# A change to a kernel

A Trainium2 kernel in raw Bass. Each change is traced through the code before it is run; then its result is given, and at the end why.

## The inputs

The reference program's inputs, by name, type and shape:

~~~text
L0_attn_x: float32 [8, 1024, 256]
L0_attn_Wq: float32 [256, 128]
L0_attn_Wk: float32 [256, 128]
L0_attn_Wv: float32 [256, 256]
L0_attn_Wg: float32 [256, 256]
L0_attn_Wgk1: float32 [256, 16]
L0_attn_Wgk2: float32 [16, 128]
L0_attn_bgk2: float32 [128]
L0_attn_Wout: float32 [256, 256]
L0_attn_rms_w: float32 [64]
L0_ffn_ln1_w: float32 [256]
L0_ffn_ln2_w: float32 [256]
L0_ffn_wq: float32 [256, 256]
L0_ffn_wk: float32 [256, 256]
L0_ffn_wv: float32 [256, 256]
L0_ffn_wo: float32 [256, 256]
L0_ffn_gate_w: float32 [8, 256]
L0_ffn_w1: float32 [8, 512, 256]
L0_ffn_w2: float32 [8, 256, 512]
L0_ffn_w3: float32 [8, 512, 256]
~~~

## The kernel

This version passes the check below. Parts that the changes do not touch are left out, as marked.

~~~python
from contextlib import ExitStack
import concourse.bass as bass
from concourse import mybir
def stage_semaphore(nc, stage, name):
    sem = nc.alloc_semaphore(name)
    stage.semaphores.append(sem)
    return sem
class Stage(ExitStack):
    def __init__(self, nc):
        super().__init__()
        self.nc, self.semaphores = nc, []
    def __exit__(self, *error):
# ... lines 13 to 17 left out
def gla_and_projections(nc, ctx, x, Wq, Wk, Wv, Wg, Wgk1, Wgk2, bgk2, Wout, rms_w,
                        ln1_w, wq, wk, wv, x1_d, norm, qk_d, v_d, pair0, n_batches=8):
    P, D, T = 128, 256, 4
# ... lines 21 to 27 left out
    def sb(name, shape, dt=f32):
        return ctx.enter_context(nc.sbuf_tensor("a_" + name, shape, dt))
# ... lines 30 to 36 left out
    ident, ones = sb("ident", [P, P]), sb("ones", [P, P])
# ... lines 38 to 54 left out
    S = sb("S", [P, NC + 1, DV])
# ... lines 56 to 87 left out
    def _(sp):
# ... lines 89 to 95 left out
        for h in range(3):
            sp.dma_start(xin[:, h], x_v[h]).then_inc(s[f"x_in{h}"], 16)
        for dst, src in loads:
            sp.dma_start(dst, src).then_inc(s["w_in"], 16)
# ... lines 100 to 113 left out
        def store_sum(h):
# ... lines 115 to 118 left out
            if h + 3 < N:
                sp.dma_start(xin[:, h % 3], x_v[h + 3]).then_inc(s[f"x_in{h % 3}"], 16)
        def load_first_pair():
# ... lines 122 to 125 left out
            for h in range(2):
                for tile, parts in zip((pair0.qst, pair0.kst), pair0.rows(0, qk_d, h)):
                    for j, src in enumerate(parts):
                        sp.dma_start(tile[64 * h + 16 * j:64 * h + 16 * j + 16, :].bitcast(f32), src).then_inc(s["pair0_in"], 16)
# ... lines 130 to 143 left out
    def _(act):
        A = nc.scalar
        def input(f):
# ... lines 147 to 149 left out
            A.copy(xT[:], p_f[:, 0:2]).then_inc(s["xT_done"], 1)
# ... lines 151 to 155 left out
        def outputs(h):
            if not 0 <= h < N:
                return
            A.copy(o_s[:].rearrange("p t d -> p (t d)"), p_g[:, 0:2].rearrange("p a c -> p (a c)")).then_inc(s["o_s_done"], 1)
# ... lines 160 to 168 left out
        def q_k(f):
# ... lines 170 to 172 left out
            A.copy(q_s[:], p_f[:, 0, :]).then_inc(s["q_done"], 1)
            act.wait_ge(s["k_ps"], f + 1)
            A.copy(k_s[:], p_f[:, 1, :]).then_inc(s["k_done"], 1)
        def values_and_gate(f, tiles):
            if not 0 <= f < N:
                return
            for t in tiles:
                act.wait_ge(s["vg_ps"], f * T + (t + 1))
                A.copy(V[:, t], p_f[:, VG_BANK[t], 0:D])
                A.activation(G[f % 2][:, t], p_f[:, VG_BANK[t], D:2 * D], ACT.Silu).then_inc(s["vg_taken"], 1)
# ... lines 183 to 196 left out
        def keys(f):
# ... lines 198 to 200 left out
            A.copy(khat[:], p_f[:, 3].rearrange("p (t c) -> p t c", t=T)).then_inc(s["khat_done"], 1)
# ... lines 202 to 207 left out
        def states(f, part):
# ... lines 209 to 212 left out
            act.wait_ge(s["S_step"], f * NC + 8 * part + 7)
# ... lines 214 to 216 left out
        def rounded(h, j):
# ... lines 218 to 222 left out
            A.copy(hi[:, j], p_g[:, j]).then_inc(s["hi_done"], 1)
# ... lines 224 to 253 left out
    def _(dve):
        V_ = nc.vector
# ... lines 256 to 261 left out
        def statistics(f):
            if not 0 <= f < N:
                return
            dve.wait_ge(s[f"x_in{f % 3}"], f // 3 * 16 + 16)
# ... lines 266 to 279 left out
        def input_low(f):
# ... lines 281 to 283 left out
            V_.tensor_tensor(xTl[:], p_f[:, 0:2], xT[:].bitcast(f32), ALU.subtract).then_inc(s["xTl_done"], 1)
# ... lines 285 to 289 left out
        def gate_minimum(f):
# ... lines 291 to 293 left out
            V_.tensor_scalar(zm[:], p_f[:, 2, :], bgk_s[:, 0:1], 0.0, ALU.add, ALU.min).then_inc(s["zm_done"], 1)
        def outputs(h):
# ... lines 296 to 300 left out
            V_.tensor_tensor(ov, ov, rs[:].rearrange("p (a o) -> p a o", o=1).to_broadcast([P, T * H, DV]), ALU.mult).then_inc(s["on_done"], 1)
            dve.wait_ge(s["on_done"], h + 1)
            dve.wait_ge(s["vg_taken"], h * T + T)
            V_.tensor_tensor(o_s[:], o_s[:], G[h % 2][:], ALU.mult).then_inc(s["og_done"], 1)
        def gates(f):
# ... lines 306 to 309 left out
            V_.tensor_tensor(zm[:], zm[:], za[:], ALU.subtract).then_inc(s["g0"], 1)
            dve.wait_ge(s["g0"], f + 1)
            V_.tensor_scalar(zm[:], zm[:], 1.0 / 16.0, -3.0, ALU.mult, ALU.max).then_inc(s["g1"], 1)
        def running_sums(f):
# ... lines 314 to 316 left out
            V_.tensor_tensor_scan(cum[:], keep[:], zm[:], 0.0, ALU.mult, ALU.add).then_inc(s["cum_done"], 1)
# ... lines 318 to 321 left out
            V_.tensor_tensor(tail[:].rearrange("p (c j) -> p c j", j=C),
                             cc[:, :, C - 1:C].to_broadcast([P, NC, C]), cc, ALU.subtract).then_inc(s["tail_done"], 1)
        def layer_sum(h):
# ... lines 325 to 329 left out
            V_.tensor_tensor(x1[:], p_g[:, 0:2].rearrange("p a (e c) -> p (a e) c", e=2), xin[:, h % 3], ALU.add).then_inc(s["x1_done"], 1)
# ... lines 331 to 338 left out
        def decayed(f):
# ... lines 340 to 345 left out
            V_.tensor_tensor(qt[:], q_s[:], e_in[:], ALU.mult).then_inc(s["qtkt"], 1)
# ... lines 347 to 361 left out
        def attention_input_low(h):
            if not 0 <= h < N:
                return
            for k in range(2):
                dve.wait_ge(s["xrT_done"], 2 * h + (k + 1))
                V_.scalar_tensor_tensor(xrTl[:, k], p_g[:, 2 + k], ln1w_s[:, k:k + 1], xrT[:, k].bitcast(f32), ALU.mult, ALU.subtract).then_inc(s["xrTl_done"], 1)
# ... lines 368 to 373 left out
        def states(f):
# ... lines 375 to 385 left out
            for c in range(NC):
# ... lines 387 to 390 left out
                V_.scalar_tensor_tensor(S[:, c + 1], S[:, c], decay[:, c:c + 1], p_f[:, c % 4, (c // 4) * DV:(c // 4 + 1) * DV],
                                        ALU.mult, ALU.add).then_inc(s["S_step"], 1)
        def rests(h, parts):
            if not 0 <= h < N:
                return
            for j in parts:
                dve.wait_ge(s["hi_done"], 4 * h + j + 1)
                V_.tensor_tensor(lo[:, j], p_g[:, j], hi[:, j].bitcast(f32), ALU.subtract).then_inc(s["lo_done"], 1)
        statistics(0)
        normalise(0)
        for j in range(3):
# ... lines 402 to 405 left out
            V_.tensor_tensor(out[1], p_g[:, j], out[0].bitcast(f32), ALU.subtract).then_inc(s["wT_done"], 1)
# ... lines 407 to 413 left out
        V_.tensor_tensor(W_f[1][:], front_raw, W_f[0][:].bitcast(f32), ALU.subtract).then_inc(s["front_done"], 1)
# ... lines 415 to 435 left out
    def _(pool):
# ... lines 437 to 446 left out
        def front_root(f):
# ... lines 448 to 450 left out
            g.tensor_scalar(rstd[:], mv[:, :, 1], EPS, None, ALU.add).then_inc(s["rstd_eps"], 1)
            pool.wait_ge(s["rstd_eps"], f + 1)
            g.tensor_tensor(rstd[:], rstd[:], mhalf[:, 0:T], ALU.pow).then_inc(s["rstd_done"], 1)
        def output_roots(h):
# ... lines 455 to 457 left out
            g.tensor_scalar(rs[:], ss[:], EPS, None, ALU.add).then_inc(s["rs_eps"], 1)
            pool.wait_ge(s["rs_eps"], h + 1)
            g.tensor_tensor(rs[:], rs[:], mhalf[:], ALU.pow).then_inc(s["rs_done"], 1)
        def key_tails(f):
# ... lines 462 to 465 left out
            g.tensor_tensor(kh[:], k_s[:], e_tail[:], ALU.mult).then_inc(s["kh_done"], 1)
        def input_roots(h):
# ... lines 468 to 471 left out
            g.tensor_scalar(roots[:, 0], mvb[:, :, 1], EPS, None, ALU.add).then_inc(s["roots_eps"], 1)
# ... lines 473 to 475 left out
        def queries(f):
# ... lines 477 to 480 left out
            g.tensor_tensor(qh[:], q_s[:], e_cum[:], ALU.mult).then_inc(s["qh_done"], 1)
# ... lines 482 to 496 left out
    def _(pe):
        mm, tr = nc.tensor.matmul, nc.tensor.transpose
# ... lines 499 to 514 left out
        def product(out, wide, x, w, low_ready=None):
            terms = [(0, 0, 0), (0, 0, 1), (0, 1, 0), (0, 1, 1), (1, 0, 0), (1, 0, 1)]
            for i, (px, pw, k) in enumerate(terms):
                if i == 4 and low_ready:
                    pe.wait_ge(*low_ready)
                a, b = (x(px, k), w(pw, k)) if wide else (w(pw, k), x(px, k))
                last = mm(out, a, b, start=(i == 0), stop=(i == 5))
            return last
        def transposes(dst, src, done, each=False):
# ... lines 524 to 544 left out
        def values_and_gate(f, t):
# ... lines 546 to 549 left out
            product(p_f[:, VG_BANK[t], :], True, lambda part, k: (xT, xTl)[part][:, k, t * P:(t + 1) * P],
                    lambda part, k: W_f[part][:, k, COLUMNS["vg"]]).then_inc(s["vg_ps"], 1)
# ... lines 552 to 668 left out
def softmax_attention(nc, ctx, qk_d, v_d, o_d, rd_d, x1_d, wo, gate_w, ln2_w, pair0, ahead, n_batches=8):
    P, N, KT = 128, 1024, 8
# ... lines 671 to 680 left out
    def sb(name, shape, dt=f32):
        return ctx.enter_context(nc.sbuf_tensor("b_" + name, shape, dt))
# ... lines 683 to 688 left out
    ident = sb("ident", [P, P])
# ... lines 690 to 723 left out
    def _(sp):
# ... lines 725 to 745 left out
        def load_weights():
            sp.dma_start(ahead.wo_raw[:], wo.rearrange("(k p) n -> p k n", p=P)).then_inc(s["ahead_w"], 16)
            sp.dma_start(ahead.gw_raw[:], gate_w).then_inc(s["ahead_w"], 16)
            with nc.allow_non_contiguous_dma("256 weights, once"):
                sp.dma_start(ahead.ln2[:], ln2_w.rearrange("(k p) -> p k", p=P)).then_inc(s["ahead_w"], 16)
# ... lines 751 to 781 left out
        for half in range(2):
# ... lines 783 to 790 left out
    def _(act):
# ... lines 792 to 794 left out
        def evacuate(n, half):
            act.wait_ge(s["pv_done"], n * KT + 2)
            act.wait_ge(s["o_free"], n + 1)
            nc.scalar.copy(oT[half][:], p_o[:]).then_inc(s["oT_done"], 1)
# ... lines 799 to 814 left out
    def _(pool):
# ... lines 816 to 819 left out
        g.memset(ident[:], 0.0).then_inc(s["ident0"], 1)
        pool.wait_ge(s["ident0"], 1)
        g.affine_select(out=ident[:], in_=ident[:], compare_op=ALU.not_equal, fill=1.0, base=0, pattern=[[-1, P]], channel_multiplier=1).then_inc(s["id"], 1)
# ... lines 823 to 826 left out
        g.memset(ahead.ident[:], 0.0).then_inc(s["ahead_id0"], 1)
        g.iota(head_i[:], [[1, 16], [0, 16]], base=0, channel_multiplier=-1).then_inc(s["ahead_n"], 1)
        pool.wait_ge(s["ahead_id0"], 1)
        g.affine_select(out=ahead.ident[:], in_=ahead.ident[:], compare_op=ALU.not_equal, fill=1.0, base=0, pattern=[[-1, P]], channel_multiplier=1).then_inc(s["ahead_id"], 1)
        pool.wait_ge(s["ahead_id"], 1)
        def split(pair, half):
# ... lines 833 to 837 left out
            g.tensor_tensor(hl[:, :, 1], mxq[half][:], hl[:, :, 0].bitcast(f32), ALU.subtract).then_inc(s["hl_done"], 1)
# ... lines 839 to 851 left out
    def _(dve):
        V_ = nc.vector
# ... lines 854 to 879 left out
        V_.tensor_tensor(den_part[1][:], den[:], den_part[0][:].bitcast(f32), ALU.subtract).then_inc(s["den_done"], 1)
    @block.tensor
    def _(pe):
        mm, tr = nc.tensor.matmul, nc.tensor.transpose
        def max_half(pair, r, half):
# ... lines 885 to 888 left out
            mm(p_m[j % 2][:, kh * 512:(kh + 1) * 512], qst[r][rows(h), qt * P:(qt + 1) * P], kst[r][rows(h), kh * 512:(kh + 1) * 512], start=True, stop=True).then_inc(s["m_ps"], 1)
        def max_transpose(pair, bank):
# ... lines 891 to 893 left out
            tr(p_e[bank][0:32, 0:P], hl[:].rearrange("p h k c -> p (h k c)").bitcast(f32), ident[:]).then_inc(s["mT_ps"], 1)
# ... lines 895 to 917 left out
        for half in range(2 * LEAD):
# ... lines 919 to 922 left out
        for part in range(2):
            for g in range(4):
                mm(p_o[32 * g:32 * g + 32, part * 256:part * 256 + 256], vst[RING - 1][:, 0, 0, :], probs[BUFS - 2][:, 0:256], start=(part == 0), stop=False, skip_group_check=True)
        def body(pair, i, r, more1, more, more3):
            pe.wait_ge(s[f"m_in{r}"], i * 32 + 32)
            def scores(e):
                kt, h, a, u = e // 4, e % 4 // 2, e % 2, slot(e) if more1 else e
                pe.wait_ge(s["e_done"], pair * SLOTS + (u + 1))
                mm(p_e[u % EB][:], kst[r][rows(h), kt * P:(kt + 1) * P], qst[r][rows(h), a * 512:(a + 1) * 512], start=True, stop=True).then_inc(s["e_ps"], 1)
# ... lines 932 to 955 left out
        for part in range(2):
            values(PAIRS * KT - 1, part)
class ProjectionTiles:
    def __init__(self, nc, ctx, ident):
        P, D, HT = 128, 256, 512
        f32, f32r = mybir.dt.float32, mybir.dt.float32r
        def sb(name, shape, dt=f32):
            return ctx.enter_context(nc.sbuf_tensor("c_" + name, shape, dt))
        self.wo_raw, self.gw_raw, self.ln2 = sb("wo_raw", [P, 2, D]), sb("gw_raw", [8, D]), sb("ln2", [P, 2])
        self.ident, self.heads = ident, sb("heads", [32, 2, P], f32r)
# ... lines 966 to 973 left out
def output_projection_and_gate(nc, ctx, ahead, o_d, rd_d, x1_d, norm, out_d, xg_d, ones_r, lower_r, slots, counts, w1, w3, w2, raw, n_batches=8):
    P, D, T, NE = 128, 256, 4, 8
# ... lines 976 to 979 left out
    def sb(name, shape, dt=f32):
        return ctx.enter_context(nc.sbuf_tensor("c_" + name, shape, dt))
    wo_raw, gw_raw, ln2, ident, heads, oin, rd, x1 = ahead.wo_raw, ahead.gw_raw, ahead.ln2, ahead.ident, ahead.heads, ahead.oin, ahead.rd, ahead.x1
# ... lines 983 to 991 left out
    NT = 2 * n_batches * T
    REGION = NT * P
    C = 2 * T
    i32 = mybir.dt.int32
# ... lines 996 to 1017 left out
    def _(sp):
# ... lines 1019 to 1027 left out
            sp.dma_start(sums[:, a], o_v[n_batches - 1, a, :, 16, :].rearrange("g (c j) -> g c j", c=8)).then_inc(s["sums_in"], 16)
        def body(n, half, b, b_next, before, after):
            if n + 2 < N:
                sp.wait_ge(s["oT_done"], n + 1)
                load_output(half, b + 1)
                load_inverses(half, b + 1)
            if after:
                sp.wait_ge(s["in_free"], n + 2)
# ... lines 1036 to 1042 stand in the diff
        g = nc.gpsimd
        g.memset(mhalf[:], -0.5)
        g.memset(lower[:], 1.0)
        g.memset(within[:], 1.0)
        g.iota(expert_i[:], [[1, NE]], base=0, channel_multiplier=0).then_inc(s["iota_done"], 1)
        pool.wait_ge(s["iota_done"], 1)
        g.memset(within[:, :, 0], 0.0)
        g.affine_select(out=lower[:], in_=lower[:], compare_op=ALU.is_gt, fill=0.0, base=0, pattern=[[1, P]], channel_multiplier=-1).then_inc(s["lower_done"], 1)
        def body(n, half, b, b_next, before, after):
            pool.wait_ge(s["ms_done"], n * T + (T + 1))
            g.tensor_scalar(r_s[:], ms[:], EPS, None, ALU.add).then_inc(s["ms_eps"], 1)
# ... lines 1054 to 1057 left out
    def _(act):
        def router_input(n):
            act.wait_ge(s["xgT_ps"], n + 1)
            nc.scalar.mul(xgT[:, 0], p3[:, 0], ln2[:, 0:1])
            nc.scalar.mul(xgT[:, 1], p3[:, 1], ln2[:, 1:2]).then_inc(s["xgT_done"], 1)
# ... lines 1063 to 1065 left out
        def store_rows(n):
            act.wait_ge(s["xg_done"], n + 1)
            act.wait_ge(s["share_done"], n + 1)
# ... lines 1069 to 1072 left out
        def layer_input(n, half, b):
# ... lines 1074 to 1077 left out
            i.then_inc(s["y_done"], 1)
# ... lines 1079 to 1082 left out
        def body(n, half, b, b_next, before, after):
# ... lines 1084 to 1089 left out
            act.wait_ge(s["h_done"], 2 * n1)
# ... lines 1091 to 1103 left out
        for half in (0, 1):
# ... lines 1105 to 1108 left out
    def _(dve):
        V_ = nc.vector
        for n, c in (("in_free", 2), ("ms_done", 1)):
            dve.sem_inc(s[n], c)
        def normalised(n, half, b, before):
# ... lines 1114 to 1118 left out
            V_.tensor_tensor(oT[half][:], oin[half][:], p1[:], ALU.mult).then_inc(s["oT_done"], 1)
# ... lines 1120 to 1129 left out
        V_.tensor_tensor(sums_part[1][:], sums[:], sums_part[0][:].bitcast(f32), ALU.subtract).then_inc(s["sums_done"], 1)
        def choose(n):
# ... lines 1132 to 1143 left out
            V_.tensor_tensor(diff[:], top[:, :, 1], top[:, :, 0], ALU.subtract).then_inc(s["diff_done"], 1)
            dve.wait_ge(s["tidx_done"], n + 1)
            V_.tensor_copy(chosen[:], tidx[:, :, 0:2]).then_inc(s["chosen_done"], 1)
        def count(n):
# ... lines 1148 to 1156 left out
            V_.tensor_tensor_scan(cum[r][:].rearrange("p e c -> p (e c)"), within[:].rearrange("p e c -> p (e c)"), hot[r][:].bitcast(f32).rearrange("p e c -> p (e c)"), 0.0, ALU.mult, ALU.add).then_inc(s["cum_done"], 1)
# ... lines 1158 to 1162 left out
        def place(n):
            r = n % 2
            dve.wait_ge(s["slot_ps"], n + 1)
            V_.tensor_tensor(where[:], p5[:], hot[r][:, :, 1:].bitcast(f32), ALU.mult).then_inc(s["where_done"], 1)
            dve.wait_ge(s["where_done"], n + 1)
            V_.reduce_sum(slots[:, n * C:(n + 1) * C], where[:].rearrange("p e c -> p c e"), AX.X).then_inc(s["slot_done"], 1)
        def shares(n):
            dve.wait_ge(s["ed_done"], n + 1)
            V_.tensor_scalar(den[:], ed[:], 1.0, None, ALU.add).then_inc(s["den_done"], 1)
# ... lines 1172 to 1174 left out
            V_.tensor_tensor(xg[n % 3][:, :, D + 1], ed[:], xg[n % 3][:, :, D], ALU.mult).then_inc(s["share_done"], 1)
# ... lines 1176 to 1180 left out
        V_.tensor_scalar(hot[0][:, :, 0], expert[:], float(REGION // P), None, ALU.mult).then_inc(s["start_done"], 1)
        dve.sem_inc(s["hot_done"], 1)
        def body(n, half, b, b_next, before, after):
# ... lines 1184 to 1187 left out
            dve.wait_ge(s["y_done"], n1)
            if before:
                dve.wait_ge(s["xg_done"], n)
            for a in range(2):
                V_.tensor_tensor(h[:, 2 * a:2 * a + 2], p2[:, a].rearrange("p (e c) -> p e c", e=2), y[:, 2 * a:2 * a + 2], ALU.add).then_inc(s["h_done"], 1)
            dve.wait_ge(s["h_done"], 2 * n1)
            if b > 0:
                dve.wait_ge(s[f"st{half}"], b * 16)
            V_.tensor_tensor(base[half][:], h[:], x1[half][:], ALU.add).then_inc(s["base_done"], 1)
# ... lines 1197 to 1218 left out
    def _(pe):
        mm, tr = nc.tensor.matmul, nc.tensor.transpose
# ... lines 1221 to 1248 left out
        def places(n):
# ... lines 1250 to 1254 left out
            mm(p5[:], lower_r[:], hot[r][:, :, 1:], start=False, stop=True).then_inc(s["slot_ps"], 1)
        def body(n, half, b, b_next, before, after):
            n1 = n + 1
            pe.wait_ge(s["oT_done"], n1)
            for t in range(T):
                if before and t % 2 == 0:
                    pe.wait_ge(s["h_done"], 2 * n - 1 + t // 2)
# ... lines 1262 to 1277 left out
def invert_places_and_transpose_weights(nc, ctx, ident, ones_r, lower_r, slots, counts, raw, token_of, pick, expert_of, w1, w3, w2, up_hi, up_lo, w2T, NT, TILES):
    P, D, I, NE = 128, 256, 512, 8
    C2 = 2 * NT
    REGION = NT * P
    f32, i32 = mybir.dt.float32, mybir.dt.int32
    ALU, AX = mybir.AluOpType, mybir.AxisListType
    def sb(name, shape, dt=f32):
        return ctx.enter_context(nc.sbuf_tensor("r_" + name, shape, dt))
# ... lines 1286 to 1296 left out
    past, ex = sb("past", [P, TILES], mybir.dt.bfloat16), sb("ex", [P, TILES])
    ones_b = sb("ones_b", [NE, P], mybir.dt.bfloat16)
    is_pad = [sb(f"is_pad{r}", [P, 2, P], mybir.dt.bfloat16) for r in range(2)]
    is_first = [sb(f"is_first{r}", [P, TILES], mybir.dt.bfloat16) for r in range(2)]
    first_i, none_i, pad_i = sb("first_i", [P, TILES], i32), sb("none_i", [P, TILES], i32), sb("pad_i", [P, TILES], i32)
    valid, empty_i, inv_i, choice_i, before_i = sb("valid", [P, TILES]), sb("empty_i", [P, TILES], i32), sb("inv_i", [P, TILES], i32), sb("choice_i", [P, TILES], i32), sb("before_i", [P, TILES], i32)
    val_i, val = spare[1][:, 0:C2], sb("val", [P, C2])
    base_i, base = sb("base_i", [P, NE], i32), sb("base", [P, NE])
    total, full, full_i, tiles, end, begin = sb("total", [P, NE]), sb("full", [P, NE]), sb("full_i", [P, NE], i32), sb("tiles", [P, NE]), sb("end", [P, NE]), sb("begin", [P, NE])
    slot_i, of_i, hi_i, lo_i = (spare[r][:, 0:C2] for r in range(2, 6))
    of, hi, lo = sb("of", [P, C2]), sb("hi", [P, C2]), sb("lo", [P, C2])
    first, first_sum = lo_tiles[:, 8:16].rearrange("p r (c e) -> p (r c) e", e=NE), sb("first_sum", [P, C2])
    p_s = ctx.enter_context(nc.psum_tensor("r_p_s", [P, 512], f32))
    p_n, p_rank, p_ex, p_pad = p_s[:, 0:NE], p_s[:, 16:32].rearrange("p (j e) -> p j e", j=2), p_s[:, 32:32 + TILES], p_s[:, 256:256 + TILES]
    p_inv = ctx.enter_context(nc.psum_tensor("r_p_inv", [P, TILES], f32))
    p_w = [ctx.enter_context(nc.psum_tensor(f"r_p_w{r}", [P, 512], f32)) for r in range(6)]
    names = ("iotas", "other_done", "past_done", "ex_ps", "pads", "pad_ps", "ones_done", "n_ps", "dve", "hot", "inv_ps", *(f"raw_in{j}" for j in range(3)), *(f"wT_ps{j}" for j in range(6)), *(f"hi_done{j}" for j in range(4)), *(f"rest_ps{j}" for j in range(4)), *(f"free{j}" for j in range(6)), "less_done")
    s = {n: stage_semaphore(nc, ctx, "r_" + n) for n in names}
    block = ctx.enter_context(nc.Block())
    @block.sync
    def _(sp):
# ... lines 1318 to 1324 stand in the diff
            for j in range(6):
                act.wait_ge(s[f"wT_ps{j}"], e + 1)
                if j < 4:
                    nc.scalar.copy(up_hi[:, e, j // 2, j % 2], p_w[j][:]).then_inc(s[f"hi_done{j}"], 1)
                else:
                    nc.scalar.copy(w2T[:, e, 2 * j - 8:2 * j - 6].rearrange("p a n -> p (a n)"), p_w[j][:]).then_inc(s[f"free{j}"], 1)
            for j in range(4):
                act.wait_ge(s[f"rest_ps{j}"], e + 1)
                nc.scalar.copy(up_lo[:, e, j // 2, j % 2], p_w[j][:]).then_inc(s[f"free{j}"], 1)
    @block.gpsimd
    def _(pool):
# ... lines 1336 to 1338 left out
        g.iota(lanes_i[:], [[0, TILES]], base=0, channel_multiplier=1)
# ... lines 1340 to 1342 left out
    def _(dve):
        V_ = nc.vector
# ... lines 1345 to 1353 left out
        V_.tensor_scalar(less[:], ident[:], -1.0, None, ALU.mult).then_inc(s["less_done"], 1)
# ... lines 1355 to 1382 left out
        V_.tensor_scalar(other[:], chose[:], -1.0, 1.0, ALU.mult, ALU.add).then_inc(s["other_done"], 1)
        then(V_.tensor_tensor(own[:], end[:], ident[:, 0:NE], ALU.mult))
        then(V_.reduce_sum(end_of[:], own[:], AX.X))
        V_.tensor_scalar(past[:], iota[:, 0:TILES], end_of[:, 0:1], None, ALU.is_ge).then_inc(s["past_done"], 1)
        def column(c):
# ... lines 1388 to 1391 left out
            V_.tensor_scalar(is_hi[r][:], iota[:, 0:TILES], hi[:, c:c + 1], val[:, c:c + 1], ALU.is_equal, ALU.mult).then_inc(s["hot"], 1)
# ... lines 1393 to 1428 left out
        then(V_.tensor_scalar(inv_i[:], p_inv[:], -1.0, 0.0, ALU.add, ALU.max))
        V_.tensor_scalar(choice_i[:], inv_i[:], 1, None, ALU.bitwise_and)
        then(V_.tensor_scalar(token_of[:], inv_i[:], 1, None, ALU.arith_shift_right))
        then(V_.tensor_copy(before_i[:, 1:TILES], token_of[:, 0:TILES - 1]))
        then(V_.copy_predicated(before_i[:], first_i[:], pad_i[:]))
        then(V_.copy_predicated(before_i[:], none_i[:], lanes_i[:]))
        V_.copy_predicated(token_of[:], empty_i[:], before_i[:])
        then(V_.tensor_tensor(pick[:, :, 1], choice_i[:], valid[:], ALU.mult))
        then(V_.tensor_tensor(pick[:, :, 0], valid[:], pick[:, :, 1], ALU.subtract))
    @block.tensor
    def _(pe):
        mm, tr = nc.tensor.matmul, nc.tensor.transpose
        pe.wait_ge(s["ones_done"], 1)
        mm(p_n, ones[:], counts[:], start=True, stop=True).then_inc(s["n_ps"], 1)
        def column(c):
            pe.wait_ge(s["hot"], c + 1)
            mm(p_inv[:], is_lo[c % RING][:], is_hi[c % RING][:], start=(c == 0), stop=(c == C2 - 1), skip_group_check=True).then_inc(s["inv_ps"], 1)
        def transposes(e, j):
            if e > 0:
                pe.wait_ge(s[f"raw_in{j}"], e * 16)
            for half in range(2):
                b = 2 * j + half
                if e > 0:
# ... lines 1452 to 1460 stand in the diff
                        last = tr(p_w[b][:, i * P:(i + 1) * P], src, ident[:])
                last.then_inc(s[f"wT_ps{b}"], 1)
        def rest(e, b):
            pe.wait_ge(s[f"hi_done{b}"], e + 1)
            mm(p_w[b][:], less[:], up_hi[:, e, b // 2, b % 2], start=False, stop=True, skip_group_check=True).then_inc(s[f"rest_ps{b}"], 1)
        def pads(e):
            pe.wait_ge(s["pads"], e + 1)
            for j in range(2):
                last = mm(p_pad, is_pad[e % 2][:, j], is_first[e % 2][:], start=(e == 0 and j == 0), stop=(e == NE - 1 and j == 1), skip_group_check=True)
# ... lines 1470 to 1472 left out
        for e in range(NE):
# ... lines 1474 to 1477 left out
            if e == 0:
                pe.wait_ge(s["other_done"], 1)
                mm(p_rank, lower_r[:], other[:], start=True, stop=False, skip_group_check=True)
                mm(p_rank[:, 1], ones_r[:], other[:, 0], start=False, stop=True, skip_group_check=True)
                pe.wait_ge(s["past_done"], 1)
                mm(p_ex, ones_b[:], past[0:NE, :], start=True, stop=True).then_inc(s["ex_ps"], 1)
            if e > 0:
                pads(e - 1)
            if e == NE - 1:
# ... lines 1487 to 1540 stand in the diff
            for q in range(4):
                m = i * 4 + q
                if q < gathers:
                    gather(m + 6, (q + 2) % 4)
                scatter(m, q, i, not first or q > 0)
        round(0, True, 4)
        with pool.Fori(1, TILES // 4 - 2) as i:
            round(i, False, 4)
        round(TILES // 4 - 2, False, 2)
        round(TILES // 4 - 1, False, 0)
# ... lines 1551 to 1562 stand in the diff
        with act.Fori(1, TILES // 2) as i:
            for r in (0, 1):
                activated(i * 2 + r, r)
                transposed(i * 2 + (r - 1), 1 - r)
        transposed(TILES - 1, 1)
    @block.vector
# ... lines 1569 to 1574 stand in the diff
            for k in range(2):
                last = V_.tensor_scalar(xh[r][:, k], p_x[:, k], ln2[:, k:k + 1], None, ALU.mult)
            last.then_inc(s["xh_done"], 1)
            dve.wait_ge(s["xh_done"], m + 1)
            for k in range(2):
# ... lines 1580 to 1606 stand in the diff
        round(0, True, 4)
# ... lines 1608 to 1615 stand in the diff
        def expert(m):
            return pe.value_load(expert_of[0:1, bass.ds(m + 1, 1)], min_val=0, max_val=NE - 1)
        def input_transposes(m, q, count):
            pe.wait_ge(s[f"x_in{q}"], count)
            if m is not None:
                pe.wait_ge(s["xT_done"], m)
            for k in range(2):
                last = tr(p_x[:, k, :], xs[q][:, k * P:(k + 1) * P], ident[:])
            last.then_inc(s["xT_ps"], 1)
        def up(m, r, e):
            pe.wait_ge(s["xT_done"], m + 1)
            parts = [(xh, up_hi, 0), (xh, up_lo, 0), (xl, up_hi, 0), (xh, up_hi, 1), (xh, up_lo, 1), (xl, up_hi, 1)]
            for u in range(2):
                for j, (x, w, k) in enumerate(parts):
                    last = mm(p_up[r][:, u], x[r][:, k], w[:, bass.ds(e, 1), u, k, :].rearrange("p o n -> p (o n)"), start=(j == 0), stop=(j == 5))
                last.then_inc(s["up_ps"], 1)
# ... lines 1632 to 1644 stand in the diff
        def round(i, first, more):
            if not first:
                e2, e1 = expert(i * 8 - 2), expert(i * 8 - 1)
            for q in range(8):
                m = i * 8 + q
# ... lines 1650 to 1655 stand in the diff
                    inner_transposes(m - 1, 1 - r)
                if q < more:
                    input_transposes(m + 2, (q + 2) % 4, i * 32 + 16 * ((q + 2) // 4 + 1))
                e2, e1 = (e1 if not first or q > 0 else None), e
        round(0, True, 8)
        with pe.Fori(1, TILES // 8 - 1) as i:
            round(i, False, 8)
        round(TILES // 8 - 1, False, 6)
        e1 = expert(TILES - 1)
        e2 = expert(TILES - 2)
        down(TILES - 2, 0, e2)
        inner_transposes(TILES - 1, 1)
        down(TILES - 1, 1, e1)
def layer_kernel(nc, x, Wq, Wk, Wv, Wg, Wgk1, Wgk2, bgk2, Wout, rms_w, ln1_w, ln2_w, wq, wk, wv, wo, gate_w, w1, w2, w3, out):
    B, N, D = x.shape
    P = 128
    NT = B * N // P
    NE = gate_w.shape[0]
    TILES = 2 * NT + NE
    f32, i32 = mybir.dt.float32, mybir.dt.int32
# ... lines 1676 to 1681 left out
    xg_d = nc.dram_tensor("xg_d", (B * N, D + 2), f32).ap()
    out_d = out.rearrange("b n d -> (b n) d")
    with ExitStack() as ctx:
        def sb(name, shape, dt=f32):
            return ctx.enter_context(nc.sbuf_tensor(name, shape, dt))
        norm = sb("norm", [P, NT, 2])
        counts, ident = sb("counts", [P, NE]), sb("ident", [P, P])
        ones_r, lower_r = sb("ones_r", [P, P], mybir.dt.float32r), sb("lower_r", [P, P], mybir.dt.float32r)
        token_of, pick = sb("token_of", [P, TILES], i32), sb("pick", [P, TILES, 2])
        expert_of = sb("expert_of", [1, TILES + 1], i32)
        first = ExitStack()
        pair0 = FirstPair(nc, first)
# ... lines 1694 to 1700 stand in the diff
            with Stage(nc) as stage:
                softmax_attention(nc, stage, qk_d, v_d, o_d, rd_d, x1_d, wo, gate_w, ln2_w, pair0, ahead, B)
            first.close()
            with Stage(nc) as stage:
                output_projection_and_gate(nc, stage, ahead, o_d, rd_d, x1_d, norm, out_d, xg_d, ones_r, lower_r, slots, counts, w1, w3, w2, raw, B)
# ... lines 1706 to 1716 stand in the diff
_OUTS = [((8, 1024, 256), "float32")]
def kernel(**inputs):
    import numpy as _np
    import concourse.bacc as _bacc
    from concourse import mybir as _mybir
    from concourse.bass_utils import run_bass_kernel_spmd as _run
    nc = _bacc.Bacc("TRN2", target_bir_lowering=False, num_devices=1)
    arrays, args = {}, []
    for name in _INS:
        a = _np.ascontiguousarray(inputs[name])
        arrays[f"in_{name}_dram"] = a
        args.append(nc.dram_tensor(f"in_{name}_dram", a.shape, _mybir.dt.from_np(a.dtype), kind="ExternalInput").ap())
    for i, (shape, dtype) in enumerate(_OUTS):
        dt = _mybir.dt.from_np(_np.dtype(dtype))
        args.append(nc.dram_tensor(f"out_{i}_dram", shape, dt, kind="ExternalOutput").ap())
# ... lines 1732 to 1735 left out
~~~

## The check

Each version is built for the chip and then run in the instruction-level simulator with its race detector on. The run must end, and the outputs must be finite and agree with the reference within bounds. A version can fail by a data race, a semaphore race, a deadlock, NaN or inf, wrong values, a read of memory that it has not written, or a refusal by the build. The simulator fills memory that was never written with NaN and refuses most reads of bytes that still belong to an earlier tile. The race detector takes semaphore waits and drains, with what follows from them, as order. Queue order serves between TensorE's matmuls and transposes, except in the row-tile case below; on another engine it does not order a compute instruction's write after an earlier compute instruction's read, whatever the distance. It also counts as data races, when nothing orders them, two engines on one PSUM bank and 32-partition quadrant, reads included; two matmuls from different row tiles of one tiling mode into one bank and quadrant; and two Pool instructions in which different Q7 cores both read or both write the same 16 partitions, the cores being counted from each operand's start partition. A wait on an engine's compute instruction covers its earlier compute instructions. Most reads of SBUF or PSUM bytes last written under another tensor's name are refused, padding included.

## Change 1, to the kernel above

~~~diff
--- before.py
+++ after.py
@@ -1036,7 +1036,7 @@
                 sp.dma_start(x1[1 - half][:], x1_v[n + 1]).then_inc(s[f"in{1 - half}"], 16)
         halves(sp, body)
         for j, src in enumerate((w1[0].rearrange("(a p) d -> p a d", p=P), w3[0].rearrange("(a p) d -> p a d", p=P), w2[0].rearrange("(a p) i -> p a i", p=P))):
-            sp.dma_start(raw[j][:].rearrange("p (a d) -> p a d", a=src.shape[1]), src).then_inc(s["raw_in"], 16)
+            sp.dma_start(raw[j].rearrange("p (a d) -> p a d", a=src.shape[1]), src).then_inc(s["raw_in"], 16)
         sp.wait_ge(s["raw_in"], 48)
     @block.gpsimd
     def _(pool):
@@ -1318,7 +1318,7 @@
         for e in range(1, NE):
             for j, src in enumerate((w1[e].rearrange("(a p) d -> p a d", p=P), w3[e].rearrange("(a p) d -> p a d", p=P), w2[e].rearrange("(a p) i -> p a i", p=P))):
                 sp.wait_ge(s[f"wT_ps{2 * j + 1}"], e)
-                sp.dma_start(raw[j][:].rearrange("p (a d) -> p a d", a=src.shape[1]), src).then_inc(s[f"raw_in{j}"], 16)
+                sp.dma_start(raw[j].rearrange("p (a d) -> p a d", a=src.shape[1]), src).then_inc(s[f"raw_in{j}"], 16)
     @block.scalar
     def _(act):
         for e in range(NE):
@@ -1452,9 +1452,9 @@
                     pe.wait_ge(s[f"free{b}"], e)
                 for i in range(4):
                     if j < 2:
-                        src = raw[j][:].rearrange("p (a d) -> p a d", a=4)[:, i, half * P:(half + 1) * P]
+                        src = raw[j].rearrange("p (a d) -> p a d", a=4)[:, i, half * P:(half + 1) * P]
                     else:
-                        src = raw[j][:].rearrange("p (a i) -> p a i", a=2)[:, i % 2, (2 * half + i // 2) * P:(2 * half + i // 2 + 1) * P]
+                        src = raw[j].rearrange("p (a i) -> p a i", a=2)[:, i % 2, (2 * half + i // 2) * P:(2 * half + i // 2 + 1) * P]
                     if j < 2:
                         last = mm(p_w[b][:, i * P:(i + 1) * P], src, ident[:], start=(i == 0), stop=False, is_transpose=True, skip_group_check=True)
                     else:
@@ -1487,54 +1487,61 @@
                 pads(e)
             for i in range(per):
                 column(e * per + i)
-def experts(nc, ctx, ident, xg_d, up_hi, up_lo, w2T, ln2_w, token_of, pick, expert_of, out_d, TILES):
+def experts(nc, ctx, ident, xg_d, up_hi, up_lo, w2T, raw, ln2_w, token_of, pick, expert_of, out_d, TILES):
     P, D, I, NE = 128, 256, 512, 8
     f32, f32r, i32 = mybir.dt.float32, mybir.dt.float32r, mybir.dt.int32
     ALU, ACT = mybir.AluOpType, mybir.ActivationFunctionType
     def sb(name, shape, dt=f32):
         return ctx.enter_context(nc.sbuf_tensor("d_" + name, shape, dt))
-    ln2 = sb("ln2", [P, 2])
-    tok, to = [sb(f"tok{r}", [P, 1], i32) for r in range(4)], [sb(f"to{r}", [P, 1], i32) for r in range(2)]
-    xs = [sb(f"xs{r}", [P, D + 2]) for r in range(4)]
-    part, share = [sb(f"part{r}", [P, 2]) for r in range(4)], [sb(f"share{r}", [P, 1]) for r in range(4)]
+    SPLIT = 3
+    w2_hi = sb("w2_hi", [P, NE, I // P, D], f32r)
+    w2_lo = sb("w2_lo", [P, NE, SPLIT, D], f32r)
     xh, xl = [sb(f"xh{r}", [P, 2, P], f32r) for r in range(2)], [sb(f"xl{r}", [P, 2, P], f32r) for r in range(2)]
-    act_s, h = [sb(f"act{r}", [P, I]) for r in range(2)], [sb(f"h{r}", [P, I]) for r in range(2)]
-    hT = [sb(f"hT{r}", [P, 4, P]) for r in range(2)]
-    y = [sb(f"y{r}", [P, D]) for r in range(2)]
+    hT = sb("hT", [P, 2, SPLIT, P], f32r)
+    hT_hi, hT_lo = hT[:, 0], hT[:, 1]
+    act_s, h = raw[1][:, 0:I], raw[1][:, I:2 * I]
+    y = [raw[2][:, r * D:(r + 1) * D] for r in range(2)]
+    hT_whole = raw[2][:, 2 * D:2 * D + (4 - SPLIT) * P].rearrange("p (k t) -> p k t", k=4 - SPLIT)
+    xs = [raw[2][:, 640:640 + D + 2], *(raw[0][:, r * (D + 2):(r + 1) * (D + 2)] for r in range(3))]
+    small = raw[0][:, 3 * (D + 2):]
+    ln2, ids = small[:, 0:2], small[:, 2:8].bitcast(i32)
+    tok, to = [ids[:, r:r + 1] for r in range(4)], [ids[:, 4 + r:5 + r] for r in range(2)]
+    part, share = [small[:, 8 + 2 * r:10 + 2 * r] for r in range(4)], [small[:, 16 + r:17 + r] for r in range(4)]
+    rounded = [raw[1][:, 0:SPLIT * D].bitcast(f32r), hT[:].rearrange("p a k t -> p (a k t)")]
     p_x = ctx.enter_context(nc.psum_tensor("d_p_x", [P, 4, P], f32))
     p_up = [ctx.enter_context(nc.psum_tensor(f"d_p_up{r}", [P, 2, I], f32)) for r in range(2)]
     p_h = ctx.enter_context(nc.psum_tensor("d_p_h", [P, 4, P], f32))
     p_y = ctx.enter_context(nc.psum_tensor("d_p_y", [P, 512], f32))
     names = ("tok_done", "turn", "part_done", "share_done", *(f"x_in{r}" for r in range(4)), "xT_ps", "xh_done", "xT_done",
-             "ln_in", "up_ps", "act_done", "h_done", "hT_ps", "hT_done", "y_ps", "y_done", "to_done", "y_out0", "y_out1", "y_free")
+             "ln_in", "up_ps", "act_done", "h_done", "hT_ps", "hT_done", "hT_lo", "y_ps", "w2_in", "w2_round", "w2_rest", "w2_done", "y_done", "to_done", "y_out0", "y_out1", "y_free")
     s = {n: stage_semaphore(nc, ctx, "d_" + n) for n in names}
     block = ctx.enter_context(nc.Block())
     @block.sync
     def _(sp):
         with nc.allow_non_contiguous_dma("256 weights, once"):
-            sp.dma_start(ln2[:], ln2_w.rearrange("(k p) -> p k", p=P)).then_inc(s["ln_in"], 16)
+            sp.dma_start(ln2, ln2_w.rearrange("(k p) -> p k", p=P)).then_inc(s["ln_in"], 16)
     @block.gpsimd
     def _(pool):
         g = nc.gpsimd
         def gather(m, r):
             pool.wait_ge(s["xT_ps"], m - 3)
             pool.wait_ge(s["share_done"], m - 3)
-            g.tensor_copy(tok[r][:], token_of[:, bass.ds(m, 1)]).then_inc(s["tok_done"], 1)
+            g.tensor_copy(tok[r], token_of[:, bass.ds(m, 1)]).then_inc(s["tok_done"], 1)
             pool.wait_ge(s["tok_done"], m - 3)
             pool.sem_inc(s["turn"], 1)
-            g.indirect_dma_start(xs[r][:], None, xg_d, bass.IndirectOffsetOnAxis(ap=tok[r][:, 0:1], axis=0)).then_inc(s[f"x_in{r}"], 16)
+            g.indirect_dma_start(xs[r], None, xg_d, bass.IndirectOffsetOnAxis(ap=tok[r], axis=0)).then_inc(s[f"x_in{r}"], 16)
         def scatter(m, q, i, previous):
             r = q % 2
-            g.tensor_copy(to[r][:], token_of[:, bass.ds(m, 1)]).then_inc(s["to_done"], 1)
+            g.tensor_copy(to[r], token_of[:, bass.ds(m, 1)]).then_inc(s["to_done"], 1)
             pool.wait_ge(s["to_done"], m + 1)
             if previous:
                 pool.wait_ge(s[f"y_out{1 - r}"], i * 32 + (0, 16, 16, 32)[q])
                 pool.sem_inc(s["y_free"], 1)
             pool.wait_ge(s["y_done"], m + 1)
             pool.sem_inc(s["turn"], 1)
-            g.indirect_dma_start(out_d, bass.IndirectOffsetOnAxis(ap=to[r][:, 0:1], axis=0), y[r][:], None, compute_op=ALU.add).then_inc(s[f"y_out{r}"], 16)
+            g.indirect_dma_start(out_d, bass.IndirectOffsetOnAxis(ap=to[r], axis=0), y[r], None, compute_op=ALU.add).then_inc(s[f"y_out{r}"], 16)
         for m in range(4):
-            g.indirect_dma_start(xs[m][:], None, xg_d, bass.IndirectOffsetOnAxis(ap=token_of[:, m:m + 1], axis=0)).then_inc(s[f"x_in{m}"], 16)
+            g.indirect_dma_start(xs[m], None, xg_d, bass.IndirectOffsetOnAxis(ap=token_of[:, m:m + 1], axis=0)).then_inc(s[f"x_in{m}"], 16)
         for m in (4, 5):
             gather(m, m % 4)
         def round(i, first, gathers):
@@ -1551,12 +1558,29 @@
         pool.wait_ge(s["y_out1"], 16 * TILES // 2)
     @block.scalar
     def _(act):
+        def weights(e):
+            if e > 1:
+                act.wait_ge(s["w2_rest"], e - 1)
+            nc.scalar.copy(rounded[e % 2], w2T[:, e, 0:SPLIT].rearrange("p k n -> p (k n)")).then_inc(s["w2_round"], 1)
+        def weights_back(e):
+            act.wait_ge(s["w2_rest"], e + 1)
+            nc.scalar.copy(w2_hi[:, e, 0:SPLIT].rearrange("p k n -> p (k n)"), rounded[e % 2].bitcast(f32)).then_inc(s["w2_done"], 1)
+        for e in range(NE):
+            if e > 1:
+                weights_back(e - 2)
+                act.wait_ge(s["w2_done"], e - 1)
+            weights(e)
+        weights_back(NE - 2)
+        weights_back(NE - 1)
+        act.wait_ge(s["w2_done"], NE)
         def activated(m, r):
             act.wait_ge(s["up_ps"], 2 * m + 1)
-            nc.scalar.activation(act_s[r][:], p_up[r][:, 0], ACT.Silu).then_inc(s["act_done"], 1)
+            act.wait_ge(s["h_done"], m)
+            nc.scalar.activation(act_s, p_up[r][:, 0], ACT.Silu).then_inc(s["act_done"], 1)
         def transposed(m, r):
             act.wait_ge(s["hT_ps"], m + 1)
-            nc.scalar.copy(hT[r][:], p_h[:]).then_inc(s["hT_done"], 1)
+            nc.scalar.copy(hT_hi, p_h[:, 0:SPLIT]).then_inc(s["hT_done"], 1)
+            nc.scalar.copy(hT_whole, p_h[:, SPLIT:4]).then_inc(s["hT_done"], 1)
         activated(0, 0)
         activated(1, 1)
         transposed(0, 0)
@@ -1569,6 +1593,9 @@
     def _(dve):
         V_ = nc.vector
         dve.sem_inc(s["y_free"], 3)
+        for e in range(NE):
+            dve.wait_ge(s["w2_round"], e + 1)
+            V_.tensor_tensor(w2_lo[:, e].rearrange("p k n -> p (k n)"), w2T[:, e, 0:SPLIT].rearrange("p k n -> p (k n)"), rounded[e % 2].bitcast(f32), ALU.subtract).then_inc(s["w2_rest"], 1)
         dve.wait_ge(s["ln_in"], 16)
         def scaled(m, r):
             dve.wait_ge(s["xT_ps"], m + 1)
@@ -1580,27 +1607,33 @@
                 last = V_.scalar_tensor_tensor(xl[r][:, k], p_x[:, k], ln2[:, k:k + 1], xh[r][:, k].bitcast(f32), ALU.mult, ALU.subtract)
             last.then_inc(s["xT_done"], 1)
         def shared(m, q):
-            V_.tensor_tensor(part[q][:], xs[q][:, D:D + 2], pick[:, bass.ds(m, 1), :].rearrange("p o k -> p (o k)"), ALU.mult).then_inc(s["part_done"], 1)
+            V_.tensor_tensor(part[q], xs[q][:, D:D + 2], pick[:, bass.ds(m, 1), :].rearrange("p o k -> p (o k)"), ALU.mult).then_inc(s["part_done"], 1)
             dve.wait_ge(s["part_done"], m + 1)
-            V_.tensor_tensor(share[q][:], part[q][:, 0:1], part[q][:, 1:2], ALU.add).then_inc(s["share_done"], 1)
+            V_.tensor_tensor(share[q], part[q][:, 0:1], part[q][:, 1:2], ALU.add).then_inc(s["share_done"], 1)
         def product(m, r):
             dve.wait_ge(s["act_done"], m + 1)
             dve.wait_ge(s["up_ps"], 2 * m + 2)
-            V_.tensor_tensor(h[r][:], act_s[r][:], p_up[r][:, 1], ALU.mult).then_inc(s["h_done"], 1)
+            dve.wait_ge(s["hT_ps"], m)
+            V_.tensor_tensor(h, act_s, p_up[r][:, 1], ALU.mult).then_inc(s["h_done"], 1)
+        def transposed_low(m):
+            dve.wait_ge(s["hT_done"], 2 * m + 1)
+            V_.tensor_tensor(hT_lo, p_h[:, 0:SPLIT], hT_hi.bitcast(f32), ALU.subtract).then_inc(s["hT_lo"], 1)
         def evacuate(m, q):
             dve.wait_ge(s["y_ps"], m + 1)
             dve.wait_ge(s["y_free"], m + 2)
             dve.wait_ge(s["share_done"], m + 1)
-            V_.tensor_scalar(y[q % 2][:], p_y[:, 0:D], share[q][:, 0:1], None, ALU.mult).then_inc(s["y_done"], 1)
+            V_.tensor_scalar(y[q % 2], p_y[:, 0:D], share[q][:, 0:1], None, ALU.mult).then_inc(s["y_done"], 1)
         for m in (0, 1):
             scaled(m, m)
             shared(m, m)
         def round(i, first, more):
             for q in range(4):
                 m = i * 4 + q
-                product(m, q % 2)
                 if not first or q > 1:
                     evacuate(m - 2, (q + 2) % 4)
+                product(m, q % 2)
+                if not first or q > 0:
+                    transposed_low(m - 1)
                 if q < more:
                     scaled(m + 2, q % 2)
                     shared(m + 2, (q + 2) % 4)
@@ -1608,8 +1641,9 @@
         with dve.Fori(1, TILES // 4 - 1) as i:
             round(i, False, 4)
         round(TILES // 4 - 1, False, 2)
-        for m in (TILES - 2, TILES - 1):
-            evacuate(m, m % 4)
+        evacuate(TILES - 2, 2)
+        transposed_low(TILES - 1)
+        evacuate(TILES - 1, 3)
     @block.tensor
     def _(pe):
         mm, tr = nc.tensor.matmul, nc.tensor.transpose
@@ -1632,13 +1666,17 @@
         def inner_transposes(m, r):
             pe.wait_ge(s["h_done"], m + 1)
             for k in range(4):
-                last = tr(p_h[:, k, :], h[r][:, k * P:(k + 1) * P], ident[:])
+                last = tr(p_h[:, k, :], h[:, k * P:(k + 1) * P], ident[:])
             last.then_inc(s["hT_ps"], 1)
         def down(m, r, e):
-            pe.wait_ge(s["hT_done"], m + 1)
+            pe.wait_ge(s["hT_done"], 2 * m + 2)
+            pe.wait_ge(s["hT_lo"], m + 1)
             pe.wait_ge(s["y_done"], m)
-            for k in range(4):
-                last = mm(p_y[:, 0:D], hT[r][:, k], w2T[:, bass.ds(e, 1), k, :].rearrange("p o n -> p (o n)"), start=(k == 0), stop=(k == 3))
+            for k in range(SPLIT):
+                for j, (a, w) in enumerate(((hT_hi, w2_hi), (hT_hi, w2_lo[:]), (hT_lo, w2_hi))):
+                    mm(p_y[:, 0:D], a[:, k], w[:, bass.ds(e, 1), k, :].rearrange("p o n -> p (o n)"), start=(k == 0 and j == 0), stop=False)
+            for k in range(SPLIT, 4):
+                last = mm(p_y[:, 0:D], hT_whole[:, k - SPLIT], w2T[:, bass.ds(e, 1), k, :].rearrange("p o n -> p (o n)"), start=False, stop=(k == 3))
             last.then_inc(s["y_ps"], 1)
         input_transposes(None, 0, 16)
         input_transposes(1, 1, 16)
@@ -1650,6 +1688,8 @@
                 r = q % 2
                 e = expert(m)
                 up(m, r, e)
+                if first and q == 2:
+                    pe.wait_ge(s["w2_done"], NE)
                 if not first or q > 1:
                     down(m - 2, r, e2)
                 if not first or q > 0:
@@ -1694,7 +1734,7 @@
         with Stage(nc) as stage:
             gla_and_projections(nc, stage, flat, Wq, Wk, Wv, Wg, Wgk1, Wgk2, bgk2, Wout, rms_w,
                                 ln1_w, wq, wk, wv, x1_d, norm, qk_d, v_d, pair0, B)
-        raw = [sb(f"raw{j}", [P, 1024]) for j in range(3)]
+        raw = [sb(f"raw{j}", [P, 1024])[:] for j in range(3)]
         slots = sb("slots", [P, 2 * NT])
         with ExitStack() as tiles:
             ahead = ProjectionTiles(nc, tiles, ident)
@@ -1706,11 +1746,13 @@
         with ExitStack() as weights:
             I = w1.shape[1]
             up_hi, up_lo = (weights.enter_context(nc.sbuf_tensor(n, [P, NE, 2, D // P, I], mybir.dt.float32r)) for n in ("up_hi", "up_lo"))
-            w2T = weights.enter_context(nc.sbuf_tensor("w2T", [P, NE, I // P, D], f32))
+            down = ExitStack()
+            w2T = down.enter_context(nc.sbuf_tensor("w2T", [P, NE, I // P, D], f32))
             with Stage(nc) as stage:
                 invert_places_and_transpose_weights(nc, stage, ident, ones_r, lower_r, slots, counts, raw, token_of, pick, expert_of, w1, w3, w2, up_hi, up_lo, w2T, NT, TILES)
+            down.close()
             with Stage(nc) as stage:
-                experts(nc, stage, ident, xg_d, up_hi, up_lo, w2T, ln2_w, token_of, pick, expert_of, out_d, TILES)
+                experts(nc, stage, ident, xg_d, up_hi, up_lo, w2T, raw, ln2_w, token_of, pick, expert_of, out_d, TILES)
 _INS = ["L0_attn_x", "L0_attn_Wq", "L0_attn_Wk", "L0_attn_Wv", "L0_attn_Wg", "L0_attn_Wgk1", "L0_attn_Wgk2",
         "L0_attn_bgk2", "L0_attn_Wout", "L0_attn_rms_w", "L0_ffn_ln1_w", "L0_ffn_ln2_w", "L0_ffn_wq", "L0_ffn_wk",
         "L0_ffn_wv", "L0_ffn_wo", "L0_ffn_gate_w", "L0_ffn_w1", "L0_ffn_w2", "L0_ffn_w3"]
~~~

### Trace

1. Hunks in order.
- Projection stage: `raw[j][:]` becomes `raw[j]` in three DMAs.
- Inversion stage: the same in its DMAs and in the PE transposes.
- `experts`: takes `raw`. Adds `w2_hi`, `w2_lo` and one `hT` [P,2,3,128] f32r. Carves `act_s`, `h`, `y`, `hT_whole`, `xs`, `small` and `rounded` out of `raw`. Adds semaphores `hT_lo`, `w2_in`, `w2_round`, `w2_rest`, `w2_done`.
- Pool: operands become APs.
- ACT: weight rounding loop, `h_done` wait in `activated`, two copies in `transposed`.
- DVE: `w2_lo` loop, `hT_ps` wait in `product`, new `transposed_low`, `evacuate` moved before `product`.
- PE: single `h`, `down` with 10 matmuls, waits on `hT_done` 2m+2, `hT_lo` m+1 and `w2_done` 8.
- Kernel: `raw` holds APs; `w2T` is released before `experts`.

2. `raw` ranges, in f32 columns. raw[1]: `act_s` 0:512, `h` 512:1024, `rounded[0]` 0:768. raw[2]: `y` 0:256 and 256:512, `hT_whole` 512:640, `xs[0]` 640:898. raw[0]: `xs[1..3]` 0:774, `small` 774:1024. Inside `small`: `ln2` 0:2, ids 2:8, `part` 8:16, `share` 16:20. Only the `rounded` alias overlaps anything. The shapes agree: `SPLIT * D` is 768, and `hT` flattened is 2·3·128 = 768.

3. Space. `w2_hi` is 8·4·256·4 = 32768 bytes, `w2_lo` 24576, `xh`/`xl` 4096, `hT` 3072; with `up_hi` and `up_lo` at 65536 that makes 130048. The printed outer tensors, `raw` (12288) among them, add roughly 17 KiB. The sum stays far below about 208 KiB.

4. Is `w2T` still valid after `down.close()`? It has 32768 bytes, and `w2_hi`, of equal size, is allocated next, presumably at the same place. ACT reads `w2T[:, e, 0:SPLIT]` in `weights(e)`; DVE reads it for `w2_lo`. `weights_back(e)` writes `w2_hi[:, e, 0:SPLIT]` only after `act.wait_ge(s["w2_rest"], e + 1)`, which covers the DVE read and, through `w2_round`, the ACT read. No instruction writes `w2_hi[:, e, 3]`, so `w2T[:, e, 3]` is last written under `w2T` and is read under that name. Identical placement rests on stack-like allocation, which is not printed; a small risk remains.

5. Rounding loop, e = 0, 1, 2. `weights(0)` fills `rounded[0]` and `weights(1)` fills `rounded[1]`. At e = 2, `weights_back(0)` waits w2_rest 1, then ACT waits w2_done 1 before `weights(2)` overwrites `rounded[0]`. At e = 7, `weights_back(5)` gives w2_done 6, and `wait_ge(s["w2_done"], 6)` precedes the write. Finally w2_done reaches 8, which ACT awaits before writing `act_s` or `hT`. DVE writes `h` only after act_done 1, so the overlap at 512:768 is ordered too. PE awaits 8 before its first `down`.

6. Does the single-buffered chain deadlock? m = 0: `activated(0)` needs up_ps 1 and h_done 0. `product(0)` needs act_done 1, up_ps 2, hT_ps 0. `activated(1)` then needs h_done 1. m = 1: PE runs `up(1)`, then inner transposes of tile 0 (hT_ps 1); `product(1)` needs hT_ps 1. ACT copies tile 0 to hT_done 2 and DVE `transposed_low(0)` gives hT_lo 1. m = 2: `down(0)` needs hT_done 2, hT_lo 1, y_done 0; `evacuate(0)` needs y_ps 1; inner(1) needs h_done 2, already given; `product(2)` needs hT_ps 2.
Middle, m = 10: `down(8)` needs hT_done 18, hT_lo 9, y_done 8, all from round 9; `evacuate(8)` then follows. Tail: `evacuate(TILES-2)` follows `down(TILES-2)`, then hT_ps TILES allows both ACT copies, `transposed_low(TILES-1)`, `down` and the last `evacuate`. No cycle appears.

7. Reuse of `act_s`, `h`, `hT`. `activated(m)` waits h_done m, after the read of tile m-1. `product(m)` waits hT_ps m, after PE read `h` of m-1. `transposed(m)` waits hT_ps m+1, and PE issues inner(m) behind `down(m-1)`; matmuls complete in program order, so `hT` is free. These are closed.

8. PSUM reuse by PE. Inner(m-1) overwrites `p_h` after `down(m-2)` waited `hT_done` 2(m-2)+2 and `hT_lo` m-1, so both readers have finished. For `p_up[r]`, `up(m)` follows inner(m-2), which waited h_done m-1.

9. Can the two readers of `p_h` meet each other? `p_h` is [P,4,128] f32, exactly 2048 bytes: one bank, all four quadrants. ACT issues `nc.scalar.copy(hT_hi, p_h[:, 0:SPLIT])` with an increment and then `nc.scalar.copy(hT_whole, p_h[:, SPLIT:4])` with another. For tile 0 the first brings hT_done to 1, the second to 2. DVE issues `dve.wait_ge(s["hT_done"], 2 * m + 1)`, that is 1, and reads `p_h[:, 0:SPLIT]`. That wait covers only the first copy. The second ACT copy reads the same bank in the same quadrants.

10. Does some other wait on either side order that pair? On DVE, `product(1)` before `transposed_low(0)` awaits act_done 2, from `activated(1)`, which ACT issues before `transposed(0)`. Its hT_ps wait comes from PE before the copies. `evacuate(m-2)` depends on `down(m-2)`, which waits only for older copies. On ACT, nothing stands between the two copies, so the second does not wait for hT_lo. Middle tile 9: the copies give 19 and 20, and DVE waits 19. The tail is alike, since `evacuate(TILES-2)` precedes `transposed_low(TILES-1)` and depends only on hT_done 2·TILES-2.
The Trainium skill's PSUM page says ScalarE and VectorE reading one bank and quadrant together collide even at disjoint columns. Disjoint columns give no cover.

11. Remaining operands. `hT_lo` subtracts with one PSUM and one SBUF input; its f32r output goes to SBUF. `w2_hi`, `w2_lo`, `hT_hi` and `hT_lo` are all written as f32r by compute engines. `down` opens with k=0, j=0 `start` and closes at k=3. Nothing visibly illegal there.

12. Weighing. The pair in steps 9 and 10 is unordered for every tile and needs no particular schedule to be reported. The `w2T` lifetime is the only earlier doubt, and its reads trace cleanly. The forecast is a data race: a PSUM bank conflict on `p_h` between ACT's `hT_whole` copy and DVE's `transposed_low`.

Verdict before the run: it fails with a data race (chance of passing: 5 in 100).

### Result

The version failed with a data race.

~~~text
PsumBankConflict: PSUM bank conflict (core 0): DVE READ(d_p_h) and the earlier Activation READ(d_p_h) both use PSUM bank 5, partitions 0-31, and nothing orders them: the earlier instruction is Activation instruction #3143 and engine DVE is only synchronized with Activation instructions through #3142.
Prior Instruction I-33472 : ACT TensorCopy out=[dt.float32@raw2_set+512:[[1024, 128], [1, 128]]] in=[dt.float32@d_p_h_set+384:[[512, 128], [1, 128]]]  update:S[d_hT_done]++1
Current Instruction I-33563 : DVE TensorTensor wait:S[d_hT_done]>=1 out=[dt.float32r@d_hT_set+384:[[768, 128], [1, 384]]] in=[dt.float32@d_p_h_set:[[512, 128], [1, 384]], dt.float32@d_hT_set:[[768, 128], [1, 384]]] op=AluOpType.subtract  update:S[d_hT_lo]++1
~~~

## Trying a fix

Steps 9 and 10 found it. Activation #3143 is ACT's `hT_whole` copy, at column 384 of `d_p_h`; DVE's subtraction reads columns from 0 in the same bank after `d_hT_done` >= 1, which reaches only #3142. The wait must count both copies: 2m+2.

~~~diff
--- before.py
+++ after.py
@@ -1617,5 +1617,5 @@
             V_.tensor_tensor(h, act_s, p_up[r][:, 1], ALU.mult).then_inc(s["h_done"], 1)
         def transposed_low(m):
-            dve.wait_ge(s["hT_done"], 2 * m + 1)
+            dve.wait_ge(s["hT_done"], 2 * m + 2)
             V_.tensor_tensor(hT_lo, p_h[:, 0:SPLIT], hT_hi.bitcast(f32), ALU.subtract).then_inc(s["hT_lo"], 1)
         def evacuate(m, q):
~~~

Tile m's two copies bring `hT_done` to 2m+2, so both ACT reads of `p_h` end before DVE reads it. The second copy awaits nothing from DVE beyond what the first copy awaits, so no cycle arises. The next copies need `hT_ps` m+2, issued behind `down(m)`, which waits for `hT_lo` m+1; they cannot meet the subtraction. What remains is a hidden fault, such as the placement of the released `w2T` or the accuracy of the split product. Both look sound, so a pass is likely. Chance of passing: 90 in 100.

The patched version passed the check.

The run confirms that waiting for both copies orders the two readers of `p_h`, and that no second fault stops the check; the patched version was not run on a chip. The patch cures the fault at its source. It gives up only the overlap of DVE's subtraction with the `hT_whole` copy, which the bank rule forbids anyway, and keeps the whole change. Issuing the `hT_whole` copy first would not spare the wait for both: a wait for 2m+1 would then leave out the `hT_hi` copy, whose output the subtraction reads.

## Why change 1 failed

The deciding rule stands in the check's terms and on the Trainium skill's PSUM page: two engines on one bank and 32-partition quadrant conflict, reads included. Before the change ACT alone evacuated `p_h`, in one copy, and DVE never read it. A chip would be harmed whenever the two reads overlap: the page reports `PSUM_COLLISION` with status 1004 and mostly wrong data for colliding readers. That overlap on a chip is not run.

The trace in hindsight. The forecast was right, with the right cause; steps 9 and 10 decided it. Step 3 is false: "with `up_hi` and `up_lo` at 65536 that makes 130048". Each has 8·2·2·512·4 = 65536 bytes, so the pair takes 131072 and the sum is 64512 + 131072 = 195584. The printed outer tensors add 17060 with 64 token tiles and `TILES` 136, giving 212644 against about 212,800. "far below about 208 KiB" is therefore also false: only about 160 bytes remain, before any tensor in left-out lines. The build did accept the kernel, which settles space. Step 1 is loose in saying that `rounded` is carved out of `raw`: only `rounded[0]` is, and `rounded[1]` is a view of `hT`. Step 4 rested on a guess about stack-like placement of `w2_hi` over `w2T`; the patched version keeps that arrangement and passes, so the doubt is settled for the check.

To carry over. When one engine's evacuation of a PSUM bank is split into several reads and another engine also reads that bank, check that each of the reads that shares a 32-partition quadrant with the other engine's access is ordered before or after it, even where the columns are disjoint. A wait that counts only the first read leaves the later ones open.
